# A change to a kernel

A Trainium2 kernel in raw Bass. Each change is traced through the code before it is run; then its result is given, and at the end why.

## The inputs

From the reference program:

~~~python
kernel_name = 'mk_conv_seq_d2_conv_nchw256_r4_748b8f'
~~~

The reference program's inputs, by name, type and shape:

~~~text
x: float32 [4, 64, 32, 32]
L0_conv_W_value: float32 [64, 64]
L0_conv_b_value: float32 [64]
L0_conv_W_off: float32 [64, 64]
L0_conv_b_off: float32 [64]
L0_conv_W_attn: float32 [64, 32]
L0_conv_b_attn: float32 [32]
L0_conv_W_out: float32 [64, 64]
L0_conv_b_out: float32 [64]
L1_conv_move0_bias: float32 [1, 64, 1, 1]
L1_conv_conv_w: float32 [64, 64, 3, 3]
L1_conv_bn_gamma: float32 [64]
L1_conv_bn_beta: float32 [64]
L1_conv_move1_bias: float32 [1, 64, 1, 1]
L1_conv_prelu_a: float32 [64]
L1_conv_move2_bias: float32 [1, 64, 1, 1]
~~~

## The kernel

This version passes the check below. Parts that the changes do not touch are left out, as marked.

~~~python
from contextlib import ExitStack
import numpy as np
import concourse.bass as bass
from concourse import mybir
F32 = mybir.dt.float32
BF16 = mybir.dt.bfloat16
I32 = mybir.dt.int32
ALU = mybir.AluOpType
ACT = mybir.ActivationFunctionType
AX = mybir.AxisListType
B, C, H, W = 4, 64, 32, 32
HEADS, POINTS = 8, 4
HD = C // HEADS
HP = HEADS * POINTS
NQ = H * W
PAIR = 2
G = B // PAIR
P = PAIR * C
YH = 2
RH = H // YH
HALF = RH * W
NCH = HALF // P
TAPS = 4
NT = TAPS * TAPS
ZERO, MINUS, PLUS, OUTER = range(4)
SHIFT = {ZERO: 0, MINUS: -1, PLUS: 1}
PAD = 2
ZONE = 12
ROWS_IN_ORDER = (ZERO, OUTER, MINUS, PLUS)
COLUMNS_IN_ORDER = (ZERO, MINUS, PLUS, OUTER)
ROWS = YH * TAPS
LAST = ROWS * TAPS - 1
FIRST_PAIR = 8
THIRD_FROM = 12
SPREADS = [(t,) for t in range(FIRST_PAIR)] + [(t, t + 1) for t in range(FIRST_PAIR, LAST, 2)]
SWAPPED = [taps[1] for taps in SPREADS if len(taps) == 2]
SUM_FROM = {1: 2, 5: 6, 8: 10, 16: 18, 20: 22, 24: 26}
SUMS_BEHIND = {6: 1, 9: 5, 15: 8, 23: 16, 26: 20, 29: 24}
DVE_COLUMNS = [2] + [0] * (ROWS - 1)
GPSIMD_LINES = (0, 1, 2)
POSITIONS = [(yh, d) for yh in range(YH) for d in (1, 0)]
HATS = [(0, 1, ZERO), (0, 0, ZERO), (0, 0, MINUS), (0, 0, PLUS), (0, 0, OUTER), (0, 1, OUTER), (0, 1, MINUS), (0, 1, PLUS)]
HATS += [(1, 1, ZERO), (1, 1, OUTER), (1, 1, MINUS), (1, 1, PLUS), (1, 0, ZERO), (1, 0, MINUS), (1, 0, PLUS), (1, 0, OUTER)]
DISTANCES = [hat for hat in HATS if hat[2] != OUTER]
VP = H + 2 * PAD
VC = 2 * (W - ZONE + 2 * PAD)
HW = W // 2
CP = W + 2
K = 3
BN_EPS = 1e-5
# ... lines 51 to 54 left out
NPRM = p_pos + W
def constants():
# ... lines 57 to 67 left out
    rows = [j, -j, [-SHIFT[k] for k in SHIFT], [0.5, 0.0, -0.5], [-1.5, -1.0, -1.5]]
    rows = np.tile(np.concatenate(rows)[None], (P, 1))
    return np.concatenate([rows, sel.reshape(P, G * P), np.eye(P), avg, diff], 1).astype(np.float32)
def bf16_of(v):
    bits = np.asarray(v, np.float32).view(np.uint32)
    return (bits & np.uint32(0xFFFF0000)).view(np.float32)
def positions_in_parts():
    j = np.arange(W)
    left = (np.linspace(0.0, 1.0, W) * W - 0.5 - j).astype(np.float32)
    parts = np.zeros((P, W), np.float32)
    for n in range(3):
        parts[n] = bf16_of(left)
        left = left - parts[n]
    assert not left.any()
    return parts
# ... lines 83 to 90 left out
NCONST = c_dif + P
def deformable_attention_then_binary_conv(nc, x, const, w_in, w_out, params, w_conv, w_abs, out):
    ctx = ExitStack()
    with ctx:
        def sb(name, shape, dt=F32):
            return ctx.enter_context(nc.sbuf_tensor(name, shape, dt))
        def sem(name):
            return ctx.enter_context(nc.semaphore(name))
# ... lines 99 to 111 left out
        wcb = sb("wcb", [P, K * K, C], BF16)
# ... lines 113 to 117 left out
        RY = 6
# ... lines 119 to 125 left out
        RA, RAP = 3, 6
        a = sb("a", [P, RA, HALF])
        ap = sb("ap", [P, RAP, HALF])
        PR = 12
        prod = sb("prod", [P, PR, G, HALF])
        over_sum = sb("over", [P, 6])
        overt = lsub
        flag = sb("flag", [1, 10])
        flagi = sb("flagi", [1, 1], I32)
        x1 = sb("x1", [P, G, NQ])
        x1n = sb("x1n", [P, HALF])
        sg = sb("sg", [P, G, CP, CP], BF16)
        wabs = sb("wabs", [P, K * K * C])
        bns = sb("bns", [P, G * YH, 6])
        mv = sb("mv", [P, 2])
        st = sb("st", [P, 17])
        spare = prod[:].rearrange("p r g n -> p (r g n)")
        def share(i, n, of=spare):
            return of[:, i * NQ:(i + n) * NQ]
        zz, zr, zq, res = (share(2 * i, 2).rearrange("p (g n) -> p g n", g=G) for i in range(4))
        gxy = share(0, 2).rearrange("p (d n) -> p d n", d=2)
        gt = share(2, 2).rearrange("p (d n) -> p d n", d=2)
        gatt, gay, ga = share(4, 1), share(5, 1), share(6, 1)
        gacc = hat[:].rearrange("p y d k n -> p (y d k n)")[:, 0:G * NQ].rearrange("p (g n) -> p g n", g=G)
        banks = [ctx.enter_context(nc.psum_tensor(f"banks{i}", [P, G, HALF], F32)) for i in range(4)]
        bank = [banks[i // 2][:, i % 2, :] for i in range(8)]
        ps_w = [banks[0], banks[1], banks[3]]
        NW = len(ps_w)
        ps_out = [bank[4], bank[5]]
        ps_att = [bank[6], bank[7]]
        ps_y = [[bank[2], bank[3]], [bank[6], bank[7]]]
        ps_v = [[bank[0], bank[1]], [bank[5], bank[4]]]
        ps_off = [[bank[5], bank[4]], [bank[4], bank[5]]]
        SOFTMAX_PARTS = [(0, 0, HALF // 2), (0, HALF // 2, HALF), (1, 0, HALF)]
        ps_log = [bank[7], bank[6], bank[7]]
        ps_flag = bank[6]
        ps_pair = bank[4]
        ps_gatt = [bank[0], bank[1]]
        ps_gw = [[bank[4], bank[5]], [bank[6], bank[7]]]
        ps_gout = [[bank[0], bank[1]], [bank[2], bank[3]]]
# ... lines 166 to 195 left out
        s_acc = sem("units_projected")
# ... lines 197 to 205 left out
        s_x1low = sem("lower_x1_ready")
        s_x1swap = sem("swapped_x1_ready")
        s_sg = sem("signs_ready")
# ... lines 209 to 211 left out
        s_y = sem("conv_ready")
        s_bns = sem("bn_stats_done")
# ... lines 214 to 219 left out
        s_z = sem("z_ready")
# ... lines 221 to 234 left out
        def chunk(t, g, yh):
            return t[:, g, yh * HALF:(yh + 1) * HALF]
        def chunk_of(images, g, yh):
            src = images[PAIR * g:PAIR * (g + 1)].rearrange("b c h w -> (b c) (h w)")
            return src[:, yh * HALF:(yh + 1) * HALF]
        def rows(ap):
            return ap.rearrange("p (y x) -> p y x", x=W)
        def along(ap, d):
            n = ap.shape[1]
            return ap.unsqueeze(1).to_broadcast([P, RH, n]) if d == 0 else ap.unsqueeze(2).to_broadcast([P, n, W])
        def grouped(ap):
            return ap.rearrange("p (n k) -> p n k", k=POINTS)
        def spread_points(ap):
            return ap.unsqueeze(2).to_broadcast([P, ap.shape[1], POINTS])
        def sel_of(g):
            return cst[:, c_sel + g * P:c_sel + (g + 1) * P]
        def shape_of(t):
            yh, ky, kx = tap_of(t)
            return RH if ky != OUTER else ZONE, W if kx != OUTER else 2 * ZONE
        def size_of(t):
            n_rows, n_columns = shape_of(t)
            return n_rows * n_columns
        def first_row_of(yh, k):
            return RH - ZONE if yh and k == OUTER else 0
        def rows_of(yh, k):
            first = first_row_of(yh, k)
            return slice(first * W, (first + (RH if k != OUTER else ZONE)) * W)
        def both_zones(ap):
            r = rows(ap)
            return bass.AP(r.tensor, r.offset, [r.ap[0], [W, ap.shape[1] // W], [W - ZONE, 2], [1, ZONE]])
        def in_zones(ap):
            return ap.rearrange("p (y s x) -> p y s x", s=2, x=ZONE)
        def v_window(t, g):
            yh, ky, kx = tap_of(t)
            v = vswap if t in SWAPPED else vpad
            n_rows = shape_of(t)[0]
            if ky == OUTER:
                y0 = yh * (H - ZONE + 2 * PAD)
            else:
                y0 = PAD + yh * RH + SHIFT[ky]
            if kx == OUTER:
                return v[:, g, y0:y0 + n_rows, :].rearrange("p g y (s x) -> p g (y s) x", s=2)[:, :, :, 0:ZONE]
            x0 = PAD + SHIFT[kx]
            return v[:, g, y0:y0 + n_rows, x0:x0 + W]
        def values_of(g, yh):
            y0 = PAD + yh * RH
            return vpad[:, g, y0:y0 + RH, PAD:PAD + W]
        def as_window(t, ap):
            return ap.rearrange("p g (n x) -> p g n x", x=W if tap_of(t)[2] != OUTER else ZONE)
        def tap_of(t):
            n, column = divmod(t, TAPS)
            yh, row = divmod(n, TAPS)
            return yh, ROWS_IN_ORDER[row], COLUMNS_IN_ORDER[column]
        def is_gpsimds(t):
            return t % TAPS >= DVE_COLUMNS[t // TAPS]
        def own_index(t):
            return sum(is_gpsimds(k) == is_gpsimds(t) for k in range(t))
        def taps_of(gpsimd):
            return [t for t in range(NT * YH) if is_gpsimds(t) == gpsimd]
        def weights_at(t):
            n = size_of(t)
            return ap[:, own_index(t) % RAP, 0:n] if is_gpsimds(t) else a[:, own_index(t) % RA, 0:n]
        def factors_of(t):
            yh, ky, kx = tap_of(t)
            factor = ays[:, t // TAPS % RY, rows_of(yh, ky)]
            if kx == OUTER:
                first = first_row_of(yh, ky) * 2 * ZONE
                return both_zones(factor), in_zones(hat[:, yh, 0, kx, first:first + size_of(t)]), in_zones(weights_at(t))
            return factor, hat[:, yh, 0, kx, rows_of(yh, ky)], weights_at(t)
        def wait_for_hat(engine, yh, d, k):
            engine.wait_ge(s_hat, HATS.index((yh, d, k)) + 1)
        def products_done(t, g):
            return t + 1 + (g if t == NT * YH - 1 else 0)
        def spread_into(t):
            return ps_w[t % 2 if t < THIRD_FROM else (t - THIRD_FROM + 2) % NW]
        def unit_of(t):
            return ("sum", t) if t in SUM_FROM else ("tap", t)
        def is_swapped(unit):
            return unit[1] in SWAPPED
        def wait_for_sum(engine, t):
            k = list(SUM_FROM).index(t)
            engine.wait_ge(s_s2[k % len(s_s2)], 16 * (k // len(s_s2) + 1))
        TAPS_AFTER = {7: [4], 9: [0, 3], 11: [9, 1], 13: [7], 15: [5, 12], 17: [15], 19: [14, 8], 21: [11], 23: [13],
                      27: [16, 19, 23], 29: [17, 25, 27, 21], 31: [29]}
        TAPS_AT_END = [24, 28, 30, 20, 31]
        UNITS_AFTER = {t: [unit_of(k) for k in TAPS_AFTER[t]] for t in TAPS_AFTER}
        UNITS_AT_END = [unit_of(t) for t in TAPS_AT_END]
        UNITS = [unit for t in UNITS_AFTER for unit in UNITS_AFTER[t]] + UNITS_AT_END
        UPPER_UNITS = sum(unit[1] < NT for unit in UNITS)
        def units_done(unit, g=G - 1):
            at = UNITS.index(unit)
            return at + 1 + (g if at == len(UNITS) - 1 else 0)
        def final_chunk(n):
            yh, k = divmod(n, G)
            return yh, G - 1 - k
        def quadrant(i, g, swapped=False):
            j = i ^ g ^ swapped
            return slice(i * C, (i + 1) * C), slice(j * C, (j + 1) * C)
        block = ctx.enter_context(nc.Block())
        @block.sync
        def _(sp):
            sp.dma_start(prm[:], params).then_inc(s_prm, 16)
            sp.dma_start(chunk(xs, 1, 0), chunk_of(x, 1, 0)).then_inc(s_x[0], 16)
            sp.wait_ge(s_win, 16)
            sp.wait_ge(s_x[0], 32)
            sp.dma_start(cst[:, 0:c_avg], const[:, 0:c_avg]).then_inc(s_cst, 16)
            for g in range(G):
                sp.dma_start(chunk(xs, g, 1), chunk_of(x, g, 1)).then_inc(s_x[1], 16)
            sp.dma_start(wo[:], w_out).then_inc(s_wo, 16)
            sp.dma_start(wcf[:], w_conv).then_inc(s_late, 16)
            sp.dma_start(wab[:], w_abs).then_inc(s_late, 16)
            sp.dma_start(cst[:, c_avg:], const[:, c_avg:]).then_inc(s_late, 16)
            for yh in range(YH):
                sp.wait_ge([s_vp, s_vlow][yh], 2)
                at = slice(yh * VP // YH, (yh + 1) * VP // YH)
                for i in range(PAIR):
                    rows_in, rows_out = quadrant(i, 1)
                    sp.dma_start(vswap[rows_out, :, at], vpad[rows_in, :, at]).then_inc(s_vswap[yh], 16)
            for n in range(G * YH):
                yh, g = final_chunk(n)
                sp.wait_ge(s_res, n + 1)
                if g == 0:
                    sp.dma_start(chunk_of(out, g, yh), chunk(res, g, yh)).then_inc(s_done, 16)
                else:
                    rows_in, rows_out = quadrant(0, g)
                    sp.dma_start(chunk_of(out, g, yh)[rows_in], chunk(res, g, yh)[rows_out]).then_inc(s_done, 16)
            sp.wait_ge(s_done, 16 * (1 + PAIR) * YH)
        @block.tensor
        def _(pe):
            def base_positions(yh, d):
                at = pos_b[:, 0:W] if d == 0 else pos_b[:, yh * RH:(yh + 1) * RH]
                pe.matmul(ps_off[yh][d][:], ones_b[:], along(at, d), start=True, stop=False, skip_group_check=True)
            def offsets(yh, d):
                for g in range(G):
                    mm = pe.matmul(ps_off[yh][d][g * C:(g + 1) * C, :], wp[:, d, :], chunk(xs, g, yh), start=False, stop=True,
                                   skip_group_check=True)
                mm.then_inc(s_off, 1)
            def logits_bias(part):
                yh, first, end = SOFTMAX_PARTS[part]
                pe.matmul(ps_log[part][:, first:end], top_ones[:],
                          prm[:, p_att:p_att + HP].unsqueeze(1).to_broadcast([P, (end - first) // HP, HP]),
                          start=True, stop=False, skip_group_check=True)
            def logits(part, chunks):
                yh, first, end = SOFTMAX_PARTS[part]
                for n in chunks:
                    for g in range(G):
                        at = n * P + g * C
                        q = yh * HALF + n * P
                        mm = pe.matmul(ps_log[part][:, at:at + C], xs[:, g, q:q + P], wp[:, 2, :], start=False,
                                       stop=((n + 1) * P == end and g == G - 1), skip_group_check=True)
                if (n + 1) * P == end:
                    mm.then_inc(s_log, 1)
            def values(yh):
                for g in range(G):
                    for i in range(PAIR):
                        rows_in, rows_out = quadrant(i, g)
                        mm = pe.matmul(ps_v[yh][g][rows_out], wv[rows_in, rows_in], chunk(xs, g, yh)[rows_in], start=True, stop=True)
                mm.then_inc(s_v, 1)
            def turn(yh):
                for n in range(NCH):
                    if n == 0 or (yh == 0 and n == NCH // 2):
                        pe.wait_ge(s_prob, 3 if yh else 1 + n // (NCH // 2))
                    mm = pe.transpose(ps_att[yh][:, n * P:(n + 1) * P], prob[:, yh, n * P:(n + 1) * P], cst[:, c_eye:c_eye + P])
                mm.then_inc(s_att, 1)
            def spread(t):
                pe.wait_ge(s_ap if is_gpsimds(t) else s_a, own_index(t) + 1)
                if t == THIRD_FROM:
                    pe.wait_ge(s_ay, ROWS)
                elif t >= 2:
                    pe.wait_ge(s_p, products_done(t - (2 if t < THIRD_FROM else NW), G - 1))
                for g in range(G):
                    if t < FIRST_PAIR:
# ... lines 407 to 412 left out
                    for i in range(PAIR):
                        rows_in = slice(g * C + i * HP, g * C + (i + 1) * HP)
                        mm = pe.matmul(spread_into(t)[quadrant(i, g, t in SWAPPED)[1], g, 0:size_of(t)],
                                       sel_of(g)[rows_in, quadrant(i, g)[1]], weights_at(t)[rows_in], start=True, stop=True)
                mm.then_inc(s_w, 1)
            def sum_flag():
                pe.wait_ge(s_ov, 6)
                pe.wait_ge(s_p, products_done(LAST - 1, G - 1))
                pe.matmul(ps_flag[0:1, 0:6], ones[:, 0:1], over_sum[:], start=True, stop=True).then_inc(s_fps, 1)
            def project_image(n, swapped, g, last):
                yh, ky, kx = tap_of(n)
                for i in range(PAIR):
                    rows_in, rows_out = quadrant(i, g, swapped)
                    source, into = prod[rows_in, n % PR, g, 0:size_of(n)], ps_out[g][rows_out, rows_of(yh, ky)]
                    if kx == OUTER:
                        source, into = in_zones(source), both_zones(into)
                    mm = pe.matmul(into, wo[rows_in, rows_in], source, start=False, stop=last, skip_group_check=True)
                return mm
            def project(unit):
# ... lines 432 to 441 left out
                    pe.wait_ge(s_p, products_done(n, 0))
                at = UNITS.index(unit)
                if at and is_swapped(UNITS[at - 1]) != is_swapped(unit):
                    pe.wait_ge(s_acc, at)
                mm = project_image(n, is_swapped(unit), 0, last)
                if unit == UNITS[-1]:
                    mm.then_inc(s_acc, 1)
                    pe.wait_ge(s_p, products_done(n, 1))
                project_image(n, is_swapped(unit), 1, last).then_inc(s_acc, 1)
            def convolve_row(yh, ky, first_row, last_row):
                for kx in range(K):
                    y0 = yh * RH + first_row + ky
                    for g in range(G):
                        for i in range(PAIR):
                            rows_in, rows_out = quadrant(i, g)
                            mm = pe.matmul(ps_y[yh][g][rows_out, first_row * W:last_row * W], wcb[rows_in, ky * K + kx, :],
                                           sg[rows_in, g, y0:y0 + last_row - first_row, kx:kx + W], start=(ky == 0 and kx == 0),
                                           stop=(ky == K - 1 and kx == K - 1 and last_row == RH), skip_group_check=True)
                return mm
            def convolve_above(ky):
                convolve_row(0, ky, 0, RH if ky < K - 1 else RH - 1)
            def convolve_rest():
                convolve_row(0, 2, RH - 1, RH).then_inc(s_y, 1)
                for ky in range(K):
                    mm = convolve_row(1, ky, 0, RH)
                mm.then_inc(s_y, 1)
            pe.wait_ge(s_zero, 1)
            for n in range(3):
                pe.matmul(bank[6][:, 0:2 * P], ones[:], ones[:].unsqueeze(1).to_broadcast([P, 2, P]), start=True, stop=True)
            pe.wait_ge(s_top, 2)
            pe.wait_ge(s_prm, 16)
            logits_bias(0)
            logits_bias(1)
            pe.wait_ge(s_top, 3)
# ... lines 476 to 513 left out
            pe.wait_ge(s_wc, 1)
            pe.wait_ge(s_sg, 2)
            pe.wait_ge(s_zero, 3)
            convolve_above(0)
# ... lines 518 to 522 left out
            with pe.If(beyond > 0):
                pe.wait_ge(s_x1low, 1)
                pe.wait_ge(s_x1swap, 4)
                for n in range(2 * NCH):
                    mm = pe.transpose(ps_gatt[n // NCH][:, (n % NCH) * P:(n % NCH + 1) * P],
                                      prob[:, n // NCH, (n % NCH) * P:(n % NCH + 1) * P], cst[:, c_eye:c_eye + P])
                mm.then_inc(s_gt, 1)
                with pe.Fori(0, NQ) as key:
                    pe.wait_ge(s_ga, key + 1)
                    for g in range(G):
                        for yh in range(YH):
                            mm = pe.matmul(ps_gw[yh][g][:], sel_of(g), ga[:, yh * HALF:(yh + 1) * HALF],
                                           start=True, stop=True)
                    mm.then_inc(s_gw, 1)
                pe.wait_ge(s_gc, 1)
                for yh in range(YH):
                    for g in range(G):
                        for i in range(PAIR):
                            rows_in, rows_out = quadrant(i, g)
                            mm = pe.matmul(ps_gout[yh][g][rows_out], wo[rows_in, rows_in], chunk(gacc, g, yh)[rows_in],
                                           start=True, stop=True)
                mm.then_inc(s_go, 1)
                pe.wait_ge(s_gs, 4)
                for ky in range(K):
                    convolve_above(ky)
            pe.end_ifs()
            pe.wait_ge(s_p, products_done(NT * YH - 1, G - 1))
            pe.wait_ge(s_f1, 1)
            pe.wait_ge(s_sg, 4)
            convolve_rest()
            pe.wait_ge(s_mv, 1)
            pe.matmul(ps_pair[:, 0:2], cst[:, c_avg:c_avg + P], mv[:, 0:2], start=True, stop=True)
            pe.matmul(ps_pair[:, 2:3], cst[:, c_dif:c_dif + P], mv[:, 0:1], start=True, stop=True,
                      skip_group_check=True).then_inc(s_pair, 1)
        @block.scalar
        def _(act):
            act.dma_start(chunk(xs, 0, 0), chunk_of(x, 0, 0)).then_inc(s_x[0], 16)
            act.dma_start(win[:], w_in).then_inc(s_win, 16)
            def positions(yh, d):
                act.wait_ge(s_off, POSITIONS.index((yh, d)) + 1)
                nc.scalar.activation(u[:, d, yh, :], ps_off[yh][d][:], ACT.Identity, bias=prm[:, p_off + d:p_off + d + 1]).then_inc(s_u, 1)
            def distances(n):
                yh, d, k = DISTANCES[n]
                act.wait_ge(s_u, POSITIONS.index((yh, d)) + 1)
                if n >= 4:
                    before = DISTANCES[n - 4]
                    act.wait_ge(s_hat, HATS.index(before[:2] + (OUTER,) if before[2] == ZERO else before) + 1)
                nc.scalar.activation(tab[:, n % 4], u[:, d, yh, :], ACT.Abs, bias=cst[:, c_tap + k:c_tap + k + 1]).then_inc(s_abs, 1)
            def hats(n):
                yh, d, k = HATS[n]
                m = DISTANCES.index((yh, d, k if k != OUTER else ZERO))
                act.wait_ge(s_abs, m + 1)
                if k != OUTER:
                    nc.scalar.activation(hat[:, yh, d, k, :], tab[:, m % 4], ACT.Relu, bias=1.0, scale=-1.0).then_inc(s_hat, 1)
                elif d == 1:
                    at = rows_of(yh, k)
                    nc.scalar.activation(hat[:, yh, d, k, at], tab[:, m % 4, at], ACT.Relu,
                                         bias=cst[:, c_tap + PLUS:c_tap + PLUS + 1]).then_inc(s_hat, 1)
                else:
                    nc.scalar.activation(in_zones(hat[:, yh, d, k, 0:2 * ZONE * RH]), both_zones(tab[:, m % 4]), ACT.Relu,
                                         bias=cst[:, c_tap + PLUS:c_tap + PLUS + 1]).then_inc(s_hat, 1)
            def place_x(g, yh):
                nc.scalar.activation(ps_out[g][:], chunk(xs, g, yh), ACT.Identity).then_inc(s_xin, 1)
            def over(n):
                d, zone = divmod(n, 3)
# ... lines 588 to 592 left out
                if n >= 2:
                    act.wait_ge(s_ov, n - 1)
                nc.scalar.activation(beyond, inside, ACT.Abs, bias=cst[:, c_mid + zone:c_mid + zone + 1]).then_inc(s_ov1, 1)
                act.wait_ge(s_ov1, n + 1)
                nc.scalar.activation(beyond, beyond, ACT.Relu, bias=cst[:, c_far + zone:c_far + zone + 1],
                                     accum_out=over_sum[:, n:n + 1]).then_inc(s_ov, 1)
            def exponentials(part):
                yh, first, end = SOFTMAX_PARTS[part]
                act.wait_ge(s_sub, part + 1)
                nc.scalar.activation(ex[:, yh, first:end], lsub[:, yh, first:end], ACT.Exp).then_inc(s_exp, 1)
            exponentials(0)
            exponentials(1)
# ... lines 605 to 627 left out
            for g in range(G):
                nc.scalar.activation(values_of(g, 1), rows(ps_v[1][g][:]), ACT.Identity,
                                     bias=prm[:, p_bv:p_bv + 1]).then_inc(s_vlow, 1)
            for g in reversed(range(G)):
                act.wait_ge(s_vlow, G - g)
# ... lines 633 to 647 left out
            for n in range(6):
                over(n)
            nc.scalar.activation(st[:, 16:17], prm[:, p_bo:p_bo + 1], ACT.Identity, bias=prm[:, p_move0:p_move0 + 1]).then_inc(s_mo, 1)
            act.wait_ge(s_acc, UPPER_UNITS)
            nc.scalar.activation(x1n[:], ps_out[1][:], ACT.Identity, bias=prm[:, p_bo:p_bo + 1]).then_inc(s_x1, 1)
            nc.scalar.activation(chunk(x1, 0, 0), ps_out[0][:], ACT.Identity, bias=prm[:, p_bo:p_bo + 1]).then_inc(s_x1, 1)
            act.wait_ge(s_x1, 2)
            for g in reversed(range(G)):
                place_x(g, 1)
            act.wait_ge(s_zero, 3)
            def sign(g, yh, of, bias, done):
                nc.scalar.activation(sg[:, g, 1 + yh * RH:1 + (yh + 1) * RH, 1:1 + W], rows(of), ACT.Sign, bias=bias).then_inc(done, 1)
            act.wait_ge(s_x1, 2)
            sign(1, 0, x1n[:], prm[:, p_move0:p_move0 + 1], s_sg)
            sign(0, 0, chunk(x1, 0, 0), prm[:, p_move0:p_move0 + 1], s_sg)
            for i in range(PAIR):
                rows_in, rows_out = quadrant(i, 1)
                nc.scalar.activation(chunk(x1, 1, 0)[rows_out], x1n[rows_in], ACT.Identity).then_inc(s_x1swap, 1)
            act.wait_ge(s_late, 48)
            nc.scalar.activation(wcb[:], wcf[:].rearrange("p (k c) -> p k c", k=K * K), ACT.Sign).then_inc(s_wc, 1)
            nc.scalar.activation(wabs[:], wab[:], ACT.Abs, accum_out=st[:, 0:1]).then_inc(s_wab, 1)
            act.wait_ge(s_wab, 1)
            nc.scalar.activation(st[:, 1:2], st[:, 0:1], ACT.Identity, scale=1.0 / (K * K * C)).then_inc(s_pre, 1)
            nc.scalar.activation(st[:, 4:5], prm[:, p_beta:p_beta + 1], ACT.Identity, bias=prm[:, p_move1:p_move1 + 1]).then_inc(s_pre, 1)
            nc.scalar.activation(st[:, 5:6], prm[:, p_prelu:p_prelu + 1], ACT.Identity, scale=-1.0, bias=1.0).then_inc(s_pre, 1)
            act.wait_ge(s_pre, 1)
            nc.scalar.activation(st[:, 2:3], st[:, 1:2], ACT.Identity, scale=st[:, 1:2]).then_inc(s_pre, 1)
            nc.scalar.activation(st[:, 3:4], prm[:, p_gamma:p_gamma + 1], ACT.Identity, scale=st[:, 1:2]).then_inc(s_pre, 1)
            act.wait_ge(s_fps, 1)
            nc.scalar.activation(flag[:, 4:10], ps_flag[0:1, 0:6], ACT.Identity, accum_out=flag[:, 0:1]).then_inc(s_f1, 1)
            act.wait_ge(s_mo, 1)
            for g in range(G):
                act.wait_ge(s_acc, units_done(UNITS[-1], g))
                sign(g, 1, ps_out[g][:], st[:, 16:17], s_sg)
            for i in range(PAIR):
                rows_in, rows_out = quadrant(i, 1)
                nc.scalar.activation(chunk(x1, 1, 1)[rows_out], ps_out[1][rows_in], ACT.Identity,
                                     bias=prm[rows_in, p_bo:p_bo + 1]).then_inc(s_x1swap, 1)
            act.wait_ge(s_flag, 1)
            beyond = act.value_load(flagi[0:1, 0:1], min_val=0, max_val=1)
            with act.If(beyond > 0):
                for n in range(G * YH):
                    yh, g = divmod(n, G)
# ... lines 691 to 694 left out
            act.wait_ge(s_st, 3)
            nc.scalar.activation(st[:, 8:9], st[:, 7:8], ACT.Sqrt).then_inc(s_sd, 1)
            nc.scalar.activation(st[:, 15:16], st[:, 9:10], ACT.Identity, scale=-1.0).then_inc(s_shift, 1)
            act.wait_ge(s_k, 1)
            act.wait_ge(s_shift, 1)
            nc.scalar.activation(st[:, 12:13], st[:, 15:16], ACT.Identity, scale=st[:, 10:11], bias=st[:, 4:5]).then_inc(s_shift, 1)
            act.wait_ge(s_shift, 2)
            nc.scalar.activation(st[:, 13:14], st[:, 12:13], ACT.Identity, scale=prm[:, p_prelu:p_prelu + 1],
                                 bias=prm[:, p_move2:p_move2 + 1]).then_inc(s_shift, 1)
            act.wait_ge(s_shift, 3)
            for n in range(G * YH):
                yh, g = final_chunk(n)
                act.wait_ge(s_z, n + 1)
                nc.scalar.activation(chunk(zr, g, yh), chunk(zz, g, yh), ACT.Relu, bias=st[:, 12:13]).then_inc(s_r, 1)
                if n not in GPSIMD_LINES:
                    nc.scalar.activation(chunk(zq, g, yh), chunk(zz, g, yh), ACT.Identity, bias=st[:, 13:14],
                                         scale=prm[:, p_prelu:p_prelu + 1]).then_inc(s_q, 1)
            for n in range(G * YH):
                yh, g = final_chunk(n)
                if g == 1:
                    rows_in, rows_out = quadrant(1, g)
                    act.wait_ge(s_res, n + 1)
                    act.dma_start(chunk_of(out, g, yh)[rows_in], chunk(res, g, yh)[rows_out]).then_inc(s_done, 16)
        @block.gpsimd
        def _(pool):
            pool.memset(ones[:], 1.0).then_inc(s_zero, 1)
            pool.memset(vpad[:].rearrange("p g y x -> p (g y x)"), 0.0).then_inc(s_zero, 1)
            pool.memset(sg[:].rearrange("p g y x -> p (g y x)"), 0.0).then_inc(s_zero, 1)
            def weight(t):
                yh, ky, kx = tap_of(t)
                j = own_index(t)
                pool.wait_ge(s_ay, t // TAPS + 1)
                wait_for_hat(pool, yh, 0, kx)
                if j >= RAP:
                    pool.wait_ge(s_w, taps_of(True)[j - RAP] + 1)
                factor, near, into = factors_of(t)
                pool.tensor_tensor(into, factor, near, ALU.mult).then_inc(s_ap, 1)
            def sum_products(into):
                more = SUM_FROM[into]
                pool.wait_ge(s_p, products_done(more, G - 1))
                k = list(SUM_FROM).index(into)
                pool.dma_start(prod[:, into % PR, :, 0:size_of(into)], prod[:, more % PR, :, 0:size_of(more)],
                               accum_op=ALU.add).then_inc(s_s2[k % len(s_s2)], 16)
            for t in range(DVE_COLUMNS[0], NT * YH):
                weight(t)
                if t in SUMS_BEHIND:
                    sum_products(SUMS_BEHIND[t])
                if t == 6:
                    pool.wait_ge(s_rec, 3)
                    pool.tensor_tensor(grouped(prob[:, 1, :]), grouped(ex[:, 1, :]), spread_points(lrec[:, 1, :]),
                                       ALU.mult).then_inc(s_prob, 1)
            pool.wait_ge(s_shift, 3)
            for n in GPSIMD_LINES:
                yh, g = final_chunk(n)
                pool.wait_ge(s_z, n + 1)
                pool.tensor_scalar(chunk(zq, g, yh), chunk(zz, g, yh), prm[:, p_prelu:p_prelu + 1], st[:, 13:14], ALU.mult,
                                   ALU.add).then_inc(s_l, 1)
        @block.vector
        def _(dve):
            def softmax_max(part):
                yh, first, end = SOFTMAX_PARTS[part]
                dve.wait_ge(s_log, part + 1)
                nc.vector.tensor_reduce(lmax[:, yh, first // POINTS:end // POINTS], grouped(ps_log[part][:, first:end]), AX.X,
                                        ALU.max).then_inc(s_max, 1)
            def softmax_sub(part):
                yh, first, end = SOFTMAX_PARTS[part]
                dve.wait_ge(s_max, part + 1)
                nc.vector.tensor_tensor(grouped(lsub[:, yh, first:end]), grouped(ps_log[part][:, first:end]),
                                        spread_points(lmax[:, yh, first // POINTS:end // POINTS]), ALU.subtract).then_inc(s_sub, 1)
            def softmax_sum(part):
                yh, first, end = SOFTMAX_PARTS[part]
                dve.wait_ge(s_exp, part + 1)
                nc.vector.tensor_reduce(lsum[:, yh, first // POINTS:end // POINTS], grouped(ex[:, yh, first:end]), AX.X,
                                        ALU.add).then_inc(s_sum, 1)
            def softmax_recip(part):
                yh, first, end = SOFTMAX_PARTS[part]
                at = slice(first // POINTS, end // POINTS)
                dve.wait_ge(s_sum, part + 1)
                nc.vector.reciprocal(lrec[:, yh, at], lsum[:, yh, at]).then_inc(s_rec, 1)
            def softmax_scale(part):
                yh, first, end = SOFTMAX_PARTS[part]
                dve.wait_ge(s_rec, part + 1)
                nc.vector.tensor_tensor(grouped(prob[:, yh, first:end]), grouped(ex[:, yh, first:end]),
                                        spread_points(lrec[:, yh, first // POINTS:end // POINTS]), ALU.mult).then_inc(s_prob, 1)
            def store_upper_values():
                dve.wait_ge(s_zero, 2)
                dve.wait_ge(s_v, 1)
                for g in range(G):
                    nc.vector.tensor_scalar(values_of(g, 0), rows(ps_v[0][g][:]), prm[:, p_bv:p_bv + 1], None,
                                            ALU.add).then_inc(s_vp, 1)
            def attend(n):
                yh, row = divmod(n, TAPS)
                dve.wait_ge(s_att, yh + 1)
                if n >= RY:
                    dve.wait_ge(s_ap, sum(TAPS - c for c in DVE_COLUMNS[:n - RY + 1]))
                ky = ROWS_IN_ORDER[row]
                at = rows_of(yh, ky)
                wait_for_hat(dve, yh, 1, ky)
                nc.vector.tensor_tensor(ays[:, n % RY, at], ps_att[yh][:, at], hat[:, yh, 1, ky, at], ALU.mult).then_inc(s_ay, 1)
            def weight(t):
                yh, ky, kx = tap_of(t)
                i = own_index(t)
                dve.wait_ge(s_ay, t // TAPS + 1)
                wait_for_hat(dve, yh, 0, kx)
                if i >= RA:
                    dve.wait_ge(s_w, taps_of(False)[i - RA] + 1)
                factor, near, into = factors_of(t)
                nc.vector.tensor_tensor(into, factor, near, ALU.mult).then_inc(s_a, 1)
            def product(t):
                yh, ky, kx = tap_of(t)
# ... lines 805 to 809 left out
                if t >= PR:
# ... lines 811 to 813 left out
                    else:
                        dve.wait_ge(s_acc, units_done(unit_of(old)))
                dve.wait_ge(s_w, t + 1)
                both = slice(0, G)
                for g in ([both] if t < NT * YH - 1 else [slice(g, g + 1) for g in range(G)]):
                    n = size_of(t)
                    nc.vector.tensor_tensor(as_window(t, prod[:, t % PR, g, 0:n]), as_window(t, spread_into(t)[:, g, 0:n]),
                                            v_window(t, g), ALU.mult).then_inc(s_p, 1)
            def residual_of(yh, g, of, done):
                nc.vector.scalar_tensor_tensor(out=chunk(gacc, g, yh), in0=of[:], scalar=prm[:, p_bo:p_bo + 1],
                                               in1=chunk(xs, g, yh), op0=ALU.add, op1=ALU.add).then_inc(done, 1)
            nc.vector.memset(top_ones[:], 0.0).then_inc(s_top, 1)
            dve.wait_ge(s_top, 1)
# ... lines 827 to 843 left out
            ROW_AFTER = [0, 3, 6, 7, 9, 9, 9]
# ... lines 845 to 847 left out
                    softmax_sub(2)
                if t == 2:
                    softmax_sum(2)
                    softmax_recip(2)
                for n in range(1, ROWS):
                    if ROW_AFTER[n - 1] == t:
                        attend(n)
            dve.wait_ge(s_f1, 1)
            nc.vector.tensor_scalar(flagi[:], flag[:, 0:1], 0.0, None, ALU.is_gt).then_inc(s_flag, 1)
            dve.wait_ge(s_sg, G + 1)
            nc.vector.tensor_scalar(chunk(x1, 0, 1), ps_out[0][:], prm[:, p_bo:p_bo + 1], None, ALU.add).then_inc(s_x1low, 1)
            dve.wait_ge(s_flag, 1)
            beyond = dve.value_load(flagi[0:1, 0:1], min_val=0, max_val=1)
            with dve.If(beyond > 0):
                dve.wait_ge(s_gt, 1)
                for yh in range(YH):
                    nc.vector.tensor_copy(gatt[:, yh * HALF:(yh + 1) * HALF], ps_gatt[yh][:]).then_inc(s_gd, 1)
                    for d in range(2):
                        at = cst[:, c_abs:c_abs + W] if d == 0 else cst[:, c_abs + yh * RH:c_abs + (yh + 1) * RH]
                        nc.vector.tensor_tensor(rows(gxy[:, d, yh * HALF:(yh + 1) * HALF]), rows(u[:, d, yh, :]), along(at, d),
                                                ALU.add).then_inc(s_gd, 1)
                nc.vector.memset(gacc[:].rearrange("p g n -> p (g n)"), 0.0).then_inc(s_gd, 1)
                def general_hat(axis, key, times, into, base, done):
                    dve.wait_ge(s_gd, base)
                    nc.vector.tensor_scalar(gt[:, 0, :], gxy[:, axis, :], cst[:, bass.ds(c_neg + key, 1)], 1.0, ALU.add,
                                            ALU.add).then_inc(s_gd, 1)
                    dve.wait_ge(s_gd, base + 1)
                    nc.vector.tensor_scalar(gt[:, 1, :], gt[:, 0, :], -1.0, 2.0, ALU.mult, ALU.add).then_inc(s_gd, 1)
                    dve.wait_ge(s_gd, base + 2)
                    nc.vector.tensor_tensor(gt[:, 0, :], gt[:, 0, :], gt[:, 1, :], ALU.min).then_inc(s_gd, 1)
                    dve.wait_ge(s_gd, base + 3)
                    nc.vector.scalar_tensor_tensor(out=into, in0=gt[:, 0, :], scalar=0.0, in1=times, op0=ALU.max,
                                                   op1=ALU.mult).then_inc(done, 1)
                SETUP, PER_Y, PER_X = 7, 4, 3 + G * YH
                with dve.Fori(0, H) as key_y:
                    at_y = SETUP + key_y * (PER_Y + PER_X * W)
                    general_hat(1, key_y, gatt, gay, at_y, s_gd)
                    for half in range(2):
                        with dve.Fori(0, HW) as key_x:
# ... lines 887 to 889 left out
                            for g in range(G):
                                first = PAD * VC + PAD + half * HW
                                value = vpad[:, g].rearrange("p y x -> p (y x)")[:, bass.ds(key_y * VC + key_x + first, 1)]
                                for yh in range(YH):
                                    nc.vector.scalar_tensor_tensor(out=chunk(gacc, g, yh), in0=ps_gw[yh][g][:], scalar=value,
                                                                   in1=chunk(gacc, g, yh), op0=ALU.mult,
                                                                   op1=ALU.add).then_inc(s_gd, 1)
                dve.wait_ge(s_gd, SETUP + H * (PER_Y + PER_X * W))
                dve.sem_inc(s_gc, 1)
                dve.wait_ge(s_go, 1)
                dve.wait_ge(s_sg, 4)
                for yh in range(YH):
                    for g in range(G):
                        residual_of(yh, g, ps_gout[yh][g], s_gx)
                dve.wait_ge(s_gx, 4)
                dve.wait_ge(s_x1low, 1)
                dve.wait_ge(s_x1swap, 4)
                nc.vector.tensor_copy(x1[:, 0, :], gacc[:, 0, :]).then_inc(s_gn, 1)
                for i in range(PAIR):
                    rows_in, rows_out = quadrant(i, 1)
                    nc.vector.tensor_copy(x1[rows_out, 1, :], gacc[rows_in, 1, :]).then_inc(s_gn, 1)
                dve.wait_ge(s_gn, 3)
            dve.end_ifs()
            for n in range(G * YH):
                yh, g = divmod(n, G)
                dve.wait_ge(s_y, yh + 1)
                nc.vector.bn_stats(bns[:, n, :], ps_y[yh][g][:]).then_inc(s_bns, 1)
            dve.wait_ge(s_bns, G * YH)
            nc.vector.bn_aggr(mv[:], bns[:].rearrange("p n s -> p (n s)")).then_inc(s_mv, 1)
            dve.wait_ge(s_pair, 1)
            nc.vector.tensor_copy(st[:, 9:12], ps_pair[:, 0:3]).then_inc(s_st, 1)
            dve.wait_ge(s_st, 1)
            dve.wait_ge(s_pre, 5)
            nc.vector.scalar_tensor_tensor(out=st[:, 6:7], in0=st[:, 11:12], scalar=st[:, 11:12], in1=st[:, 10:11], op0=ALU.mult,
                                           op1=ALU.add).then_inc(s_st, 1)
            dve.wait_ge(s_st, 2)
            nc.vector.tensor_scalar(st[:, 7:8], st[:, 6:7], st[:, 2:3], BN_EPS, ALU.mult, ALU.add).then_inc(s_st, 1)
            dve.wait_ge(s_sd, 1)
            nc.vector.reciprocal(st[:, 6:7], st[:, 8:9]).then_inc(s_st, 1)
            dve.wait_ge(s_st, 4)
            nc.vector.scalar_tensor_tensor(out=st[:, 8:9], in0=st[:, 6:7], scalar=st[:, 6:7], in1=st[:, 7:8], op0=ALU.mult,
                                           op1=ALU.mult).then_inc(s_st, 1)
            dve.wait_ge(s_st, 5)
            nc.vector.tensor_scalar(st[:, 11:12], st[:, 8:9], -0.5, 1.5, ALU.mult, ALU.add).then_inc(s_st, 1)
            dve.wait_ge(s_st, 6)
            nc.vector.scalar_tensor_tensor(out=st[:, 10:11], in0=st[:, 11:12], scalar=st[:, 6:7], in1=st[:, 3:4], op0=ALU.mult,
                                           op1=ALU.mult).then_inc(s_k, 1)
            def scaled(n):
                yh, g = final_chunk(n)
                if n == 0:
                    dve.wait_ge(s_k, 1)
                    dve.wait_ge(s_x1low, 1)
                    dve.wait_ge(s_x1swap, 4)
                nc.vector.scalar_tensor_tensor(out=chunk(zz, g, yh), in0=ps_y[yh][g][:], scalar=st[:, 10:11], in1=chunk(x1, g, yh),
                                               op0=ALU.mult, op1=ALU.add).then_inc(s_z, 1)
            def prelu(n):
                yh, g = final_chunk(n)
                dve.wait_ge(s_r, n + 1)
                if n in GPSIMD_LINES:
                    dve.wait_ge(s_l, GPSIMD_LINES.index(n) + 1)
                else:
                    dve.wait_ge(s_q, n + 1 - len(GPSIMD_LINES))
                nc.vector.scalar_tensor_tensor(out=chunk(res, g, yh), in0=chunk(zr, g, yh), scalar=st[:, 5:6], in1=chunk(zq, g, yh),
                                               op0=ALU.mult, op1=ALU.add).then_inc(s_res, 1)
            scaled(0)
            scaled(1)
# ... lines 956 to 961 left out
def kernel(**inputs):
    import concourse.bacc as _bacc
    from concourse.bass_utils import run_bass_kernel_spmd as _run
    def get(name):
        return np.ascontiguousarray(inputs[name])
    def blocks(w):
        out = np.zeros((P, w.shape[1] * PAIR), w.dtype)
        for i in range(PAIR):
            out[i * w.shape[0]:(i + 1) * w.shape[0], i * w.shape[1]:(i + 1) * w.shape[1]] = w
        return out
# ... lines 972 to 976 left out
    arrays = {
# ... lines 978 to 981 left out
        "params": np.concatenate([np.tile(np.stack(params, 1), (PAIR, 1)), np.tile(get("L0_conv_b_off").reshape(HP, 2), (B, 1)),
                                  np.tile(get("L0_conv_b_attn").reshape(1, HP), (P, 1)), positions_in_parts()], 1),
        "w_conv": np.tile(conv_w.transpose(1, 2, 3, 0).reshape(C, K * K * C), (PAIR, 1)),
        "w_abs": np.tile(conv_w.reshape(C, C * K * K), (PAIR, 1)),
# ... lines 986 to 988 left out
    args = [nc.dram_tensor(n, v.shape, F32, kind="ExternalInput").ap() for n, v in arrays.items()]
    args.append(nc.dram_tensor("out_dram", (B, C, H, W), F32, kind="ExternalOutput").ap())
# ... lines 991 to 994 left out
~~~

## The check

Each version is built for the chip and then run in the instruction-level simulator with its race detector on. The run must end, and the outputs must be finite and agree with the reference within bounds. A version can fail by a data race, a semaphore race, a deadlock, NaN or inf, wrong values, a read of memory that it has not written, or a refusal by the build. The simulator fills memory that was never written with NaN and refuses most reads of bytes that still belong to an earlier tile. The race detector takes semaphore waits and drains, with what follows from them, as order. Queue order serves between TensorE's matmuls and transposes, except in the row-tile case below; on another engine it does not order a compute instruction's write after an earlier compute instruction's read, whatever the distance. It also counts as data races, when nothing orders them, two engines on one PSUM bank and 32-partition quadrant, reads included; two matmuls from different row tiles of one tiling mode into one bank and quadrant; and two Pool instructions in which different Q7 cores both read or both write the same 16 partitions, the cores being counted from each operand's start partition. A wait on an engine's compute instruction covers its earlier compute instructions. Most reads of SBUF or PSUM bytes last written under another tensor's name are refused, padding included.

## Change 1, to the kernel above

~~~diff
--- before.py
+++ after.py
@@ -136,7 +136,7 @@
         x1n = sb("x1n", [P, HALF])
         sg = sb("sg", [P, G, CP, CP], BF16)
         wabs = sb("wabs", [P, K * K * C])
-        bns = sb("bns", [P, G * YH, 6])
+        bns = sb("bns", [P, 3 * G, 6])
         mv = sb("mv", [P, 2])
         st = sb("st", [P, 17])
         spare = prod[:].rearrange("p r g n -> p (r g n)")
@@ -456,14 +456,15 @@
                             rows_in, rows_out = quadrant(i, g)
                             mm = pe.matmul(ps_y[yh][g][rows_out, first_row * W:last_row * W], wcb[rows_in, ky * K + kx, :],
                                            sg[rows_in, g, y0:y0 + last_row - first_row, kx:kx + W], start=(ky == 0 and kx == 0),
-                                           stop=(ky == K - 1 and kx == K - 1 and last_row == RH), skip_group_check=True)
+                                           stop=(ky == K - 1 and kx == K - 1), skip_group_check=True)
                 return mm
             def convolve_above(ky):
                 convolve_row(0, ky, 0, RH if ky < K - 1 else RH - 1)
-            def convolve_rest():
-                convolve_row(0, 2, RH - 1, RH).then_inc(s_y, 1)
+            def convolve_rest(part):
+                if part == 0:
+                    convolve_row(0, 2, RH - 1, RH).then_inc(s_y, 1)
                 for ky in range(K):
-                    mm = convolve_row(1, ky, 0, RH)
+                    mm = convolve_row(1, ky, part * RH // 2, (part + 1) * RH // 2)
                 mm.then_inc(s_y, 1)
             pe.wait_ge(s_zero, 1)
             for n in range(3):
@@ -548,8 +549,9 @@
             pe.end_ifs()
             pe.wait_ge(s_p, products_done(NT * YH - 1, G - 1))
             pe.wait_ge(s_f1, 1)
-            pe.wait_ge(s_sg, 4)
-            convolve_rest()
+            for part in range(YH):
+                pe.wait_ge(s_sg, G * (2 + part))
+                convolve_rest(part)
             pe.wait_ge(s_mv, 1)
             pe.matmul(ps_pair[:, 0:2], cst[:, c_avg:c_avg + P], mv[:, 0:2], start=True, stop=True)
             pe.matmul(ps_pair[:, 2:3], cst[:, c_dif:c_dif + P], mv[:, 0:1], start=True, stop=True,
@@ -655,8 +657,9 @@
             for g in reversed(range(G)):
                 place_x(g, 1)
             act.wait_ge(s_zero, 3)
-            def sign(g, yh, of, bias, done):
-                nc.scalar.activation(sg[:, g, 1 + yh * RH:1 + (yh + 1) * RH, 1:1 + W], rows(of), ACT.Sign, bias=bias).then_inc(done, 1)
+            def sign(g, yh, of, bias, done, first=0, end=RH):
+                nc.scalar.activation(sg[:, g, 1 + yh * RH + first:1 + yh * RH + end, 1:1 + W], rows(of)[:, first:end], ACT.Sign,
+                                     bias=bias).then_inc(done, 1)
             act.wait_ge(s_x1, 2)
             sign(1, 0, x1n[:], prm[:, p_move0:p_move0 + 1], s_sg)
             sign(0, 0, chunk(x1, 0, 0), prm[:, p_move0:p_move0 + 1], s_sg)
@@ -676,9 +679,10 @@
             act.wait_ge(s_fps, 1)
             nc.scalar.activation(flag[:, 4:10], ps_flag[0:1, 0:6], ACT.Identity, accum_out=flag[:, 0:1]).then_inc(s_f1, 1)
             act.wait_ge(s_mo, 1)
-            for g in range(G):
-                act.wait_ge(s_acc, units_done(UNITS[-1], g))
-                sign(g, 1, ps_out[g][:], st[:, 16:17], s_sg)
+            for first, end in ((0, RH // 2 + 1), (RH // 2 + 1, RH)):
+                for g in range(G):
+                    act.wait_ge(s_acc, units_done(UNITS[-1], g))
+                    sign(g, 1, ps_out[g][:], st[:, 16:17], s_sg, first, end)
             for i in range(PAIR):
                 rows_in, rows_out = quadrant(i, 1)
                 nc.scalar.activation(chunk(x1, 1, 1)[rows_out], ps_out[1][rows_in], ACT.Identity,
@@ -910,11 +914,12 @@
                     nc.vector.tensor_copy(x1[rows_out, 1, :], gacc[rows_in, 1, :]).then_inc(s_gn, 1)
                 dve.wait_ge(s_gn, 3)
             dve.end_ifs()
-            for n in range(G * YH):
-                yh, g = divmod(n, G)
-                dve.wait_ge(s_y, yh + 1)
-                nc.vector.bn_stats(bns[:, n, :], ps_y[yh][g][:]).then_inc(s_bns, 1)
-            dve.wait_ge(s_bns, G * YH)
+            for n in range(3 * G):
+                part, g = divmod(n, G)
+                dve.wait_ge(s_y, part + 1)
+                y = ps_y[0][g][:] if part == 0 else ps_y[1][g][:, (part - 1) * HALF // 2:part * HALF // 2]
+                nc.vector.bn_stats(bns[:, n, :], y).then_inc(s_bns, 1)
+            dve.wait_ge(s_bns, 3 * G)
             nc.vector.bn_aggr(mv[:], bns[:].rearrange("p n s -> p (n s)")).then_inc(s_mv, 1)
             dve.wait_ge(s_pair, 1)
             nc.vector.tensor_copy(st[:, 9:12], ps_pair[:, 0:3]).then_inc(s_st, 1)
~~~

### Trace

1. The hunks, in order.
- `bns` grows from [P, 4, 6] to [P, 6, 6] fp32.
- `convolve_row`: `stop` loses the `last_row == RH` term. `convolve_rest(part)` splits the yh=1 convolution into output rows 0:8 and 8:16; touches `ps_y[1]` = bank[6], bank[7], `sg`, `s_y` (now 3 increments).
- PE tail: a loop over part 0, 1 waiting on `s_sg` >= 4, then >= 6.
- `sign` takes a row range `first:end`.
- ACT lower signs become four instructions, rows (0,9) and (9,16) for g = 0, 1; they read `ps_out` = bank[4], bank[5]; `s_sg` ends at 6.
- DVE: six `bn_stats`, waiting on `s_y` >= 1, 1, 2, 2, 3, 3; `s_bns` >= 6 before `bn_aggr`.

2. Space. `bns` gains 2 × 6 × 4 = 48 bytes per partition. All six rows are written by `bn_stats(bns[:, n, :], y)`, n = 0..5, before `dve.wait_ge(s_bns, 3 * G)`. Closed.

3. `s_sg` counts. RH = 16, RH // 2 + 1 = 9. Increments, all on ACT: 1, 2 for the upper signs; 3 = (g0, rows 0:9); 4 = (g1, 0:9); 5 = (g0, 9:16); 6 = (g1, 9:16). PE waits 2·(2+0) = 4 and 2·(2+1) = 6; both are reached. One engine increments, so each value names one instruction.

4. Rows of `sg` read by PE. Sign with yh=1, first=0, end=9 writes padded rows 17..25; (9,16) writes rows 26..32; row 33 is padding from the Pool memset, ordered by `pe.wait_ge(s_zero, 3)`.
- Part 0, `convolve_row(0, 2, 15, 16)`: y0 = 17, row 17 only, written by increments 3 and 4.
- Part 0, yh=1, rows 0:8: y0 = 16 + ky, ky=2 reads rows 18..25. Highest row 25 is written by increments 3, 4. Rows 26..32, being written by signs 5 and 6, are not read.
- Part 1, rows 8:16: y0 = 24 + ky, ky=2 reads 26..33, after `s_sg` >= 6.
The split of signs matches the split of the convolution.

5. Accumulation flags. Part 0 writes columns 0:256 of bank[6]/bank[7], part 1 columns 256:512, each opening with `start=(ky == 0 and kx == 0)`. The Trainium skill, PSUM — Partial Sum Buffer, states that a first matmul clears the written-bits of the whole bank on its quadrants but leaves the data, and that the last-matmul flag has no observable effect. Part 0's group is finished before part 1's start is issued, and the same page has matmuls complete in program order, so columns 0:256 keep their sums. The earlier `stop` in `convolve_above(2)` is followed by `convolve_row(0, 2, 15, 16)` with start false, which adds to row 15 where ky = 0, 1 set the bits. `skip_group_check=True` is on each of these matmuls. Values stay right here.

6. DVE's read of `ps_out[0]`. `dve.wait_ge(s_sg, G + 1)` is unchanged at 3, then `tensor_scalar(chunk(x1, 0, 1), ps_out[0][:], ...)` reads all of bank[4]. Before the change, value 3 meant ACT's only lower read of bank[4] was complete. Now 3 is (g0, rows 0:9); ACT reads bank[4] again at increment 5, `rows(of)[:, 9:16]`, all 128 partitions. Is that read ordered with DVE's? DVE's preceding waits are `s_f1` >= 1 and `s_sg` >= 3, both before increment 5. ACT's waits before sign 5 are `s_mo` and `s_acc`; `s_acc` comes from PE's projections, none of which follow DVE's `s_x1low`. ACT's next DVE wait, `s_flag`, comes after the signs and is incremented before the DVE read. So ScalarE and VectorE read bank[4], same quadrants, with no order between them. The PSUM page of the Trainium skill counts a ScalarE read against a VectorE read in one bank and quadrant as a collision, and the check counts it as a data race. This lies on the path taken whatever `beyond` is.

7. `bn_stats` of the lower half. `s_y` increments: 1 after the last upper row, 2 after part 0, 3 after part 1.
- n = 0, 1: wait 1, read bank[2], bank[3]; PE is then writing bank[6], bank[7]. No shared bank.
- n = 2: part 1, g 0, wait `s_y` >= 2, reads `ps_y[1][0][:, 0:256]` in bank[6]. n = 3 reads bank[7] columns 0:256.
- PE after increment 2: `pe.wait_ge(s_sg, 6)`, then matmuls into `ps_y[1][g][rows_out, 256:512]`, with `rows_out` covering 0:64 and 64:128 for each g. No wait on `s_bns` stands between; the next DVE-fed wait on PE is `s_mv`, after all of part 1.
- DVE n = 2, 3 wait only for `s_y` >= 2, not 3.
The columns are disjoint, but the bank and quadrants are the same, and the page cited in step 6 says disjoint columns do not avoid the collision. TensorE writes and VectorE reads on bank[6] and bank[7] are unordered: a second data race.
- n = 4, 5: wait 3, columns 256:512, after PE's last write. Ordered.

8. The general branch. `dve.wait_ge(s_sg, 4)` before `residual_of` now covers only the first lower signs; signs 5, 6 read bank[4], bank[5]. PE in that branch waits `s_x1swap` >= 4, whose increments 3 and 4 follow sign 6 on ACT, and a wait covers earlier instructions; DVE's `s_gt` wait follows that. The ACT branch body is partly left out, and whether the branch runs depends on the data, so nothing rests on it.

9. `bn_aggr` now combines two groups of 512 elements and four of 256. Whether it weights groups by their counts, the Trainium skill does not say. This would show only as values at the end of the run, after steps 6 and 7.

10. Later readers. `ps_pair` = bank[4] is written after `pe.wait_ge(s_mv, 1)`, which follows `s_bns` >= 6, hence `s_y` >= 3, hence `s_sg` >= 6; DVE's own bank[4] read precedes `bn_aggr` on DVE. `scaled` reads `ps_y` after the same chain. No wait exceeds its increments: `s_y` 3, `s_bns` 6, `s_sg` 6.

11. Weighing. The build should accept the kernel: shapes are consistent and space barely grows. Two unordered pairs stand on the main path on every schedule, as no semaphore links them: first ACT's sign 5 against DVE's read of bank[4] (step 6), then PE's part-1 writes against `bn_stats` n = 2, 3 on bank[6] and bank[7] (step 7). Any value effect from unequal `bn_aggr` groups would come later. The expected first failure is a PSUM bank data race.

Verdict before the run: it fails with a data race (chance of passing: 3 in 100).

### Result

The version failed with a data race.

~~~text
PsumBankConflict: PSUM bank conflict (core 0): DVE READ(banks2) and the earlier Activation READ(banks2) both use PSUM bank 4, partitions 0-31, and nothing orders them: the earlier instruction is Activation instruction #73 and engine DVE is only synchronized with Activation instructions through #71.
Prior Instruction I-841 : ACT Activation wait:S[units_projected]>=26 out=[dt.bfloat16@sg_set+885:[[2312, 128], [34, 7], [1, 32]]] in=[dt.float32@banks2_set+288:[[1024, 128], [1, 224]], dt.float32@st_set+16:[[17, 128], [1, 1]], 1, 0] func=ActivationFunctionType.Sign  update:S[signs_ready]++1
Current Instruction I-1217 : DVE TensorScalarPtr wait:S[signs_ready]>=3 out=[dt.float32@x1_set+512:[[2048, 128], [1, 512]]] in=[dt.float32@banks2_set:[[1024, 128], [1, 512]], dt.float32@prm_set+1:[[74, 128], [1, 1]]] op0=AluOpType.add reverse0=False op1=AluOpType.bypass reverse1=False apply_transpose=False is_tensor_scalar_addr=False is_scalar_tensor_tensor=False is_tensor_tensor_scan=False negate_second_output=False  update:S[lower_x1_ready]++1
~~~

## Trying a fix

Step 6 found it: I-841 is ACT's sign 5 (rows 9:16, bank 4), I-1217 DVE's `tensor_scalar` behind `signs_ready` >= 3, where 5 is needed. Step 7's slip is alike: `bn_stats` n = 2, 3 needs `s_y` >= 3, leaving PE's split intact.

~~~diff
--- before.py
+++ after.py
@@ -859,5 +859,5 @@
             dve.wait_ge(s_f1, 1)
             nc.vector.tensor_scalar(flagi[:], flag[:, 0:1], 0.0, None, ALU.is_gt).then_inc(s_flag, 1)
-            dve.wait_ge(s_sg, G + 1)
+            dve.wait_ge(s_sg, 2 * G + 1)
             nc.vector.tensor_scalar(chunk(x1, 0, 1), ps_out[0][:], prm[:, p_bo:p_bo + 1], None, ALU.add).then_inc(s_x1low, 1)
             dve.wait_ge(s_flag, 1)
@@ -917,5 +917,5 @@
             for n in range(3 * G):
                 part, g = divmod(n, G)
-                dve.wait_ge(s_y, part + 1)
+                dve.wait_ge(s_y, 3 if part else 1)
                 y = ps_y[0][g][:] if part == 0 else ps_y[1][g][:, (part - 1) * HALF // 2:part * HALF // 2]
                 nc.vector.bn_stats(bns[:, n, :], y).then_inc(s_bns, 1)
~~~

Count 5 is ACT's last read of bank 4; sign 6 and the swapped copies read bank 5. Count 3 of `s_y` covers every part-1 matmul, so `bn_stats` meets no writer in banks 6 and 7. Both counts are reached without waiting on the DVE instructions they hold back, so no deadlock arises. The remaining risk is `bn_aggr` over groups of 512 and 256 elements, which gives wrong values if it does not weight by count. Chance of passing: 88 in 100.

The patched version passed the check.

The run confirms that both waits together leave no race the check sees, and that values agree with six unequal `bn_aggr` groups; the patched version was not run on a chip. It cures the fault: the first wait is exactly the count needed. The `bn_stats` wait, not tested alone, gives up reading the first lower half's statistics while PE convolves the second, an overlap that banks 6 and 7 did not allow. PE's and ACT's splits stay.

## Why change 1 failed

Two engines may not be in one PSUM bank and quadrant at once, reads included and disjoint columns too. The rule comes from the check and from the PSUM page cited in step 6, which reports an error status and mostly wrong data for colliding readers, so a run on a chip could fail in this way whenever the accesses overlap in time. Before the change, count 3 of `s_sg` named ACT's single lower sign of bank 4, and `s_y` >= 2 stood behind PE's last matmul into banks 6 and 7.

The trace in hindsight. The forecast was right, and step 6 decided it: the message names its pair. Step 7's race was never reported by a message, since the check stopped at the first fault and the patched version mends both at once; it rests on the code and the bank rule. Step 9's doubt about unequal `bn_aggr` groups is settled for the simulator only: the patched version keeps six groups and agrees within bounds. Step 8 stood beside left-out lines and rested nothing on them.

To carry over. When one semaphore-incrementing instruction is split into several, recount every wait on that semaphore, including unchanged lines, and check that each still covers every access it guards, to the data or to the PSUM bank. Disjoint columns of one bank and quadrant do not separate two engines.
